# A change to a kernel

A Trainium2 kernel in Tile. Each change is traced through the code before it is run; then its result is given, and at the end why.

## The inputs

From the reference program:

~~~python
kernel_name = 'mk_flamingo_gated_d2_seqx_r4_9e6c19'
~~~

The reference program's inputs, by name, type and shape:

~~~text
x: float32 [4, 512, 256]
ctx_2048: float32 [4, 512, 512]
g_xattn: float32 [2]
g_ffn: float32 [2]
L0_xattn_w_qkv: float32 [768, 256]
L0_xattn_w_proj: float32 [256, 256]
L0_xattn_b_proj: float32 [256]
L0_ffn_Win: float32 [256, 64]
L0_ffn_bin_: float32 [64]
L0_ffn_W1: float32 [64, 16]
L0_ffn_b1: float32 [64, 16]
L0_ffn_W2: float32 [64, 16]
L0_ffn_b2: float32 [64]
L0_ffn_Wout: float32 [64, 256]
L0_ffn_bout: float32 [256]
L1_xattn_Wq: float32 [256, 1024]
L1_xattn_Wkv: float32 [512, 2048]
L1_xattn_null_kv: float32 [2, 64]
L1_xattn_Wout: float32 [1024, 256]
L1_xattn_ln_scale: float32 [256]
L1_xattn_ln_bias: float32 [256]
L1_ffn_Wg: float32 [256, 8]
L1_ffn_bg: float32 [8]
L1_ffn_W1: float32 [8, 256, 1024]
L1_ffn_W2: float32 [8, 1024, 256]
L1_ffn_W3: float32 [8, 256, 1024]
~~~

## The kernel

This version passes the check below. Parts that the changes do not touch are left out, as marked.

~~~python
from contextlib import ExitStack
import concourse.bass as bass
import concourse.tile as tile
from concourse import mybir
from concourse.masks import make_identity
from concourse._compat import with_exitstack
FP = mybir.dt.float32
FR = mybir.dt.float32r
BF = mybir.dt.bfloat16
I32 = mybir.dt.int32
AF = mybir.ActivationFunctionType
ALU = mybir.AluOpType
AX = mybir.AxisListType
PSUM = bass.MemoryType.PSUM
DRAM = bass.MemoryType.DRAM
NOSYNC = mybir.DependencyInfo(mybir.DependencyClass.NoSync, mybir.DependencyReason.DATA)
B, N, D, C = 4, 512, 256, 512
NT = B * N
NTILE = NT // 128
QT = N // 128
# ... lines 21 to 31 stand in the diff
        self.now = 0
    def step(self, s):
        return self.at.setdefault(s, ([], [], [], [], []))
    def add(self, step, fn):
        self.step(step)[3].append(fn)
    def later(self, k, fn):
        self.step(self.now + k)[4].append(fn)
    def spread(self, first, end, fns):
        for i, fn in enumerate(fns):
            self.add(first + i * (end - first) // len(fns), fn)
# ... lines 42 to 62 left out
def tile_flamingo(ctx: ExitStack, tc: tile.TileContext, a: dict, out: bass.AP):
    nc = tc.nc
    def split(hi, lo, src, eng=None):
        (eng or nc.scalar.copy)(hi, src)
        nc.vector.tensor_tensor(lo, src, hi.bitcast(FP), ALU.subtract)
    def mm3(o, lh, ll, rh, rl, first=True, last=True):
        nc.tensor.matmul(o, lh, rh, start=first, stop=False)
        nc.tensor.matmul(o, lh, rl, start=False, stop=False)
        nc.tensor.matmul(o, ll, rh, start=False, stop=last)
    const = ctx.enter_context(tc.tile_pool(name="const", bufs=1))
    ident = const.tile([128, 128], FP, name="ident")
# ... lines 74 to 88 left out
        ops = [(lambda i=i: stats(i)) for i in range(n)]
        ops.append(lambda: nc.vector.tensor_scalar(v, mv[:, :, 1], eps, None, ALU.add))
        return ops + rsqrt(y, v, t), lambda i: (mv[:, i, 0:1], y[:, i : i + 1])
    def layernorm(dsts, srcs, eps):
        ops, of = moments(srcs, eps)
        def out(i):
            nc.vector.tensor_scalar(dsts(i), srcs[i], *of(i), ALU.subtract, ALU.mult)
        return ops + [(lambda i=i: out(i)) for i in range(len(srcs))]
    def rsqrt(y, v, t):
        def tt(o, a, b):
            return lambda: nc.vector.tensor_tensor(o, a, b, ALU.mult)
# ... lines 100 to 110 left out
    nc.gpsimd.iota(iota8, [[1, 8]], base=-8, channel_multiplier=0, allow_small_or_imprecise_dtypes=True)
    row8 = const.tile([128, 8], FP, name="row8")
    nc.gpsimd.iota(row8, [[NT, 8]], base=0, channel_multiplier=0, allow_small_or_imprecise_dtypes=True)
    tokid = const.tile([128, NTILE], I32, name="tokid")
    nc.gpsimd.iota(tokid, [[128, NTILE]], base=0, channel_multiplier=1)
    tri = const.tile([128, 128], BF, name="tri")
    nc.gpsimd.memset(tri, 1.0)
    nc.gpsimd.affine_select(tri, tri, [[1, 128]], ALU.is_gt, 0.0, base=0, channel_multiplier=-1)
    onesb = const.tile([128, 128], BF, name="onesb")
# ... lines 120 to 130 stand in the diff
    p_st = psum.enter_context(tc.tile_pool(name="p_st", bufs=2, space=PSUM))
    p_av = psum.enter_context(tc.tile_pool(name="p_av", bufs=1, space=PSUM))
    dram = ctx.enter_context(tc.tile_pool(name="dram", bufs=1, space=DRAM))
    pools = ctx.enter_context(ExitStack())
    opool = ctx.enter_context(tc.tile_pool(name="ops", bufs=3))
    wbig = pools.enter_context(tc.tile_pool(name="wbig", bufs=1))
    work = pools.enter_context(tc.tile_pool(name="work", bufs=2))
# ... lines 138 to 142 left out
        scr["k0", b] = dram.tile([3, D, 2 * N], BF, name=f"k0_{b}")
# ... lines 144 to 147 left out
    xs_d = dram.tile([8 * NT + 128, XW], FP, name="xs_d")
# ... lines 149 to 151 left out
        def part(kk, c):
            split(w[:, 0, kk, c], w[:, 1, kk, c], raw[:, kk, c])
# ... lines 154 to 156 left out
    def split3(dst, src, scale, r1=None):
        nc.scalar.activation(dst[:, 0, :], src, AF.Copy, scale=scale)
        def rest():
            r = work.tile([128, N], FP, name="r1", bufs=1) if r1 is None else r1
# ... lines 161 to 166 left out
    box = {}
# ... lines 168 to 170 left out
                box["xn", b] = work.tile([128, QT, D], FP, name="xn", bufs=1)
            return box["xn", b][:, i]
        def tr(k):
            if k == 0:
                box["xnT", b] = work.tile([128, 2, 2, N], FR, name="xnT")
            xnT, xn = box["xnT", b], box["xn", b]
            pt = p_mm.tile([128, N], FP, name="mm")
            for t in range(QT):
                nc.tensor.transpose(pt[:, t * 128 : (t + 1) * 128], xn[:, t, k * 128 : (k + 1) * 128], ident)
            nc.scalar.copy(xnT[:, 0, k], pt)
            box["pt"] = pt
        def lo(k):
            xnT = box["xnT", b]
            nc.vector.tensor_tensor(xnT[:, 1, k], box["pt"], xnT[:, 0, k].bitcast(FP), ALU.subtract)
# ... lines 185 to 203 left out
            parts = box["parts"] = work.tile([128, 3, N], BF, name="st2")
# ... lines 205 to 210 left out
            ps = p_mm.tile([128, N], FP, name="mm")
# ... lines 212 to 214 left out
            parts = box["parts"] = work.tile([128, 3, N], BF, name="st2")
# ... lines 216 to 222 left out
            ps = p_mm.tile([128, D], FP, name="mm")
# ... lines 224 to 227 left out
        first = (
            [lambda: ek(0), lambda: ek(1)] + normT(b)
            + [
                lambda: qk1(0, 0), lambda: qk2(0, 0), lambda: ek1(0), lambda: ek2(0),
                lambda: qk1(1, 0), lambda: qk2(1, 0), lambda: ek1(1), lambda: ek2(1),
                lambda: qk1(0, 1), lambda: qk2(0, 1), lambda: None, lambda: None,
# ... lines 234 to 237 left out
    tmp = pools.enter_context(tc.tile_pool(name="tmp", bufs=2))
# ... lines 239 to 242 left out
    wkv = [opool.tile([128, 2, 4, N], FR, name="ops") for _ in range(2)]
    wkv += [kvw.tile([128, 2, 4, N], FR, name=f"wkv{i}") for i in range(2)]
    raws = opool.tile([128, 2, 2048], FP, name="ops")
# ... lines 246 to 248 left out
    def ctx_load(b, ks=range(4)):
# ... lines 250 to 286 left out
        ps = p_st.tile([128, N], FP, name="st")
# ... lines 288 to 317 left out
        nv = bp.tile([12, 2, 128], FP, name="bt")
# ... lines 319 to 321 left out
        nmask = bp.tile([12, 4, 128], FP, name="bt")
        nc.sync.dma_start(nmask, a["nmask"])
        def rest():
            nv3 = bp.tile([12, 3, 128], BF, name="bt")
# ... lines 326 to 336 left out
    ET = mybir.EngineType
    ordered.enter_context(tc.manual_schedule(engines={ET.PE, ET.Activation, ET.DVE, ET.Pool}))
    def weave(main, side):
        k = 0
        for i, fn in enumerate(main):
# ... lines 342 to 356 left out
    side = [lambda: nc.scalar.activation(gt, gates, AF.Tanh)] + p0 + v0
    for b in range(B):
        for g in range(4):
# ... lines 360 to 364 left out
            for k in range(4):
# ... lines 366 to 376 left out
                if b and g == 0 and k == 0:
                    ctx_part(b, 3)
                if (b, g) > (0, 2):
                    for f in side[:2]:
# ... lines 381 to 402 stand in the diff
        win = wp.tile([128, 2, 2, 64], FR, name="win")
        todo = load_split(win, bp.tile([128, 2, 64], FP, name="bt"), a["Win"])
        rep = wp.tile([128, 8, 128], FR, name="rep")
        def to_rep(i):
            rf = bp.tile([128, 4, 128], FP, name="bt")
            nc.sync.dma_start(rf, a["rep"].rearrange("p (i f) -> p i f", i=8)[:, i : i + 4])
            todo.append(lambda: nc.vector.tensor_copy(rep[:, i : i + 4], rf))
        to_rep(0)
        to_rep(4)
        w2m = load("w2m", a["w2mask"], [128, 2, 32])
        w2c = load("w2c", a["W2c"], [128, 8])
        w2b = big[:, 512:768].rearrange("p (i f) -> p i f", i=8)
        def w2(i):
            nc.vector.tensor_scalar(w2b[:, i], w2m[:, i // 4], w2c[:, i : i + 1], None, ALU.mult)
        todo += [(lambda i=i: w2(i)) for i in range(8)]
        bpr, f0 = gated("bias0", a["b_proj"], gt[:, 0:1])
        bou, f1 = gated("bias1", a["bout"], gt[:, 2:3])
        todo += [f0, f1]
        bin_ = load("bin", a["bin_"], [64, 1])
        w1c = load("w1c", a["W1c"], [128, 8])
        b1c = load("b1c", a["b1c"], [128, 8])
# ... lines 424 to 436 stand in the diff
        ops = opool.tile([98, 12 * N], BF, name="ops")
        qo = box["qo", g] = ops[:, 0 : 4 * N].rearrange("p (h n) -> p h n", h=4)
        ko = box["ko", g] = ops[:, 4 * N :].rearrange("p (h n) -> p h n", h=4)
        nc.sync.dma_start(ko[96:98].rearrange("p h (k n) -> p (h k) n", n=128), onesb[0:2, None, :].to_broadcast([2, 32, 128]))
        rows = slice(gg * 64, gg * 64 + 64)
# ... lines 442 to 453 left out
        def one(i):
            h, t, j = i // 8, i // 2 % 4, i % 2
            ps = p_s.tile([128, N], FP, name="s")
            nc.tensor.matmul(
                ps, qo[0:96, h, t * 128 : (t + 1) * 128], ko[0:96, h, j * N : (j + 1) * N], start=True, stop=True
            )
            nc.vector.tensor_reduce(m2[:, h, t, j : j + 1], ps, AX.X, ALU.max)
# ... lines 461 to 469 left out
        def turn(mn):
            mt = p_mm.tile([32, 128], FP, name="mm")
            nc.tensor.transpose(mt, mn, ident)
            mr = tmp.tile([32, 128], BF, name="mr")
            nc.scalar.copy(mr, mt)
            nc.scalar.dma_start(qo[96:98], mr)
# ... lines 476 to 479 left out
        pt = pp.tile([128, N], FP, name="pt")
# ... lines 481 to 484 left out
        pts = box["p", g, c] = []
        def one(h):
            ps = p_st.tile([128, N], FP, name="st")
            nc.tensor.matmul(ps, ko[:, h, c * 128 : (c + 1) * 128], qo[:, h, :], start=True, stop=True)
            pts.append(exp_into(ps))
        return [(lambda h=h: one(h)) for h in range(4)]
    def side_by_side(mms):
        first = mms[-1]()
        for mm in mms[:-1]:
            tc.add_manual_dep(mm().ins, first.ins.name, NOSYNC, reason="column tiles side by side")
    def av0(g, c):
        b, gg = divmod(g, 4)
        pts, v0 = box.pop(("p", g, c)), box["v0", b]
# ... lines 498 to 508 left out
        sb = bp.tile([128, N], FP, name="bt")
        nc.scalar.copy(sb, av)
        def norm():
            ot = p_mm.tile([128, QT, 4, 32], FP, name="mm")
# ... lines 513 to 529 left out
        xt = x[:, b * QT + t, :]
# ... lines 531 to 533 left out
        def tr(k):
            o = box["o", b, k]
            pt = p_mm.tile([128, N], FP, name="mm")
            for t in range(QT):
                nc.tensor.transpose(pt[:, t * 128 : (t + 1) * 128], o[:, t, :], ident)
            oT[k] = otp.tile([128, N], FP, name="ot")
            nc.scalar.copy(oT[k], pt)
        def proj(t):
            ps = p_mm.tile([128, D], FP, name="mm")
            for k in range(2):
                nc.tensor.matmul(ps, oT[k][:, t * 128 : (t + 1) * 128], wpr[:, k, :], start=k == 0, stop=k == 1)
            add_to_x(b, t, ps, gt[:, 0:1])
        return [lambda: add_bias(b, bpr), lambda: tr(0), lambda: tr(1)] + [(lambda t=t: proj(t)) for t in range(QT)]
    def ffn0(b):
        hid, lb = {}, {}
# ... lines 549 to 551 left out
            ps = p_mm.tile([64, N], FP, name="mm")
# ... lines 553 to 557 left out
            ps = p_mm.tile([128, N], FP, name="mm")
            nc.tensor.matmul(ps, rep[:, i, :], lb["ss"], start=True, stop=True)
            hid[i] = bp.tile([128, N], FP, name="bt")
# ... lines 561 to 574 left out
            ps = p_mm.tile([128, D], FP, name="mm")
# ... lines 576 to 605 left out
            ps = p_mm.tile([128, N], FP, name="mm")
# ... lines 607 to 619 left out
            ps = p_mm.tile([128, QT, H], FP, name="mm")
# ... lines 621 to 628 left out
        b, pr = divmod(p, 8)
        ops = opool.tile([98, 8, N], FR, name="ops")
# ... lines 631 to 633 left out
        rows = slice(pr * 128, pr * 128 + 128)
# ... lines 635 to 637 left out
        for dst, hi, lo, lo2, which in ((aq, qh, ql[0:32], None, 0), (bq, qh, ql[32:64], None, 0),
                                        (ak, kh, kh[0:32], None, 1), (bk, kl, kh[32:64], None, 1)):
# ... lines 640 to 647 left out
        b, pr = divmod(p, 8)
# ... lines 649 to 652 left out
        def one(i):
            h, t = i // 4, i % 4
            ps = p_s.tile([128, N], FP, name="s")
            nc.tensor.matmul(ps, aq[0:96, h, t * 128 : (t + 1) * 128], ak[0:96, h, :], start=True, stop=True)
            nc.vector.tensor_reduce(m1[:, h, t : t + 1], ps, AX.X, ALU.max)
# ... lines 658 to 669 left out
        def turn(mn):
            mt = p_mm.tile([16, 128], FP, name="mm")
            nc.tensor.transpose(mt, mn.rearrange("p l h t -> p (l h t)"), ident)
            mr = tmp.tile([16, 128], FR, name="mr1")
            nc.scalar.copy(mr, mt)
            nc.scalar.dma_start(bq[96:98].bitcast(FP), mr.bitcast(FP))
# ... lines 676 to 687 left out
            mt = p_mm.tile([48, 128], BF, name="mm")
# ... lines 689 to 698 left out
        pts = box["p1", p, c] = []
        keys = slice(c * 128, (c + 1) * 128)
        def one(h):
            ps = p_st.tile([128, N], FP, name="st")
            nc.tensor.matmul(ps, ak[0:96, h, keys], aq[0:96, h, :], start=True, stop=False)
            nc.tensor.matmul(ps, bk[:, h, keys], bq[:, h, :], start=False, stop=True)
            pts.append(exp_into(ps))
        return [lambda: one(0), lambda: one(1)]
    def av1(p, c):
        b, pr = divmod(p, 8)
        if c == 0:
            nc.tensor.matmul(av, nvb, box["np", p], start=True, stop=False)
        pts, v = box.pop(("p1", p, c)), box["v1", b, pr // 4]
        at = pr % 4 * 128
        side_by_side([
            lambda h=h: nc.tensor.matmul(
                av[h * 64 : h * 64 + 64, :], v[:, c, at + h * 64 : at + h * 64 + 64], pts[h], start=False, stop=c == 3
            )
            for h in range(2)
        ])
        for h in range(2):
# ... lines 720 to 726 stand in the diff
        def rest():
            den = p_mm.tile([128, N], FP, name="mm")
            nc.tensor.matmul(den, ndb, box["np", p], start=True, stop=False)
            side_by_side([
                lambda h=h: nc.tensor.matmul(
                    den[h * 64 : h * 64 + 64, :], ones64, box["acc", p, h], start=False, stop=True
                )
# ... lines 734 to 785 stand in the diff
        def bias():
            nc.vector.tensor_tensor(get("L", q4), lb["ps"], bg[:, None, :].to_broadcast(q4), ALU.add)
        def wide(v):
            return v[:, :, None].to_broadcast(q4)
        def top(i):
            iota = iota8[:, None, :].to_broadcast(q4)
# ... lines 792 to 797 left out
            ops = [
                lambda: nc.vector.tensor_reduce(m(), lb["L"], AX.X, ALU.max),
                lambda: nc.vector.tensor_tensor(o(), lb["L"], wide(m()), ALU.is_equal),
                lambda: nc.vector.tensor_tensor(o(), o(), iota, ALU.mult),
                lambda: nc.vector.tensor_reduce(r(), o(), AX.X, ALU.min),
                lambda: nc.vector.tensor_tensor(o(), iota, wide(r()), ALU.is_equal),
# ... lines 804 to 814 stand in the diff
                    ps[:, i + 1 :], onesb, msk[:, i : i + 1].to_broadcast([128, n - i, E]),
                    start=False, stop=i == n - 1,
                )
        def weights():
            w = [get(f"w_{i}", [128, n]) for i in range(2)]
            return [
                lambda: nc.vector.tensor_tensor(w[1], lb["m_1"], lb["m_0"], ALU.subtract),
                lambda: nc.scalar.activation(w[1], w[1], AF.Exp),
                lambda: nc.vector.tensor_scalar(w[0], w[1], 1.0, None, ALU.add),
                lambda: nc.vector.reciprocal(w[0], w[0]),
                lambda: nc.vector.tensor_tensor(w[1], w[1], w[0], ALU.mult),
            ]
# ... lines 827 to 835 left out
                lambda: nc.vector.tensor_tensor(count, count, lb["rk"][:, n], ALU.add),
# ... lines 837 to 840 left out
        def row(j, i):
            xr = lb["xr", j, i] = bp.tile([128, N], FP, name="bt")
            nc.vector.tensor_scalar(xr[:, 0:D], X[:, ts[j]], lb[f"w_{i}"][:, j : j + 1], None, ALU.mult)
            nc.vector.tensor_copy(xr[:, D : D + 1].bitcast(I32), tokid[:, b * QT + ts[j] : b * QT + ts[j] + 1])
        def send(j, i):
            nc.gpsimd.indirect_dma_start(
                out=xs_d[:, :], out_offset=bass.IndirectOffsetOnAxis(ap=lb["pi"][:, i, j : j + 1], axis=0),
                in_=lb["xr", j, i][:, 0:XW], in_offset=None,
            )
        def begin(t):
# ... lines 851 to 864 stand in the diff
        for i in range(2):
            nc.sync.dma_start(w[i], a["Wout1"][i * N : (i + 1) * N].rearrange("(k p) n -> p k n", p=128))
        box["gsc"], f0 = gated("bias0", a["ln_scale"], gt[:, 1:2])
        box["gbi"], f1 = gated("bias1", a["ln_bias"], gt[:, 1:2])
        st.later(2, f0)
# ... lines 870 to 923 stand in the diff
        def hi(self, n):
            for _ in range(min(n, len(self.todo))):
                get, eng = self.todo.pop(0)
                src, w, k = get()
                nc.scalar.copy(w[:, 0, k], src)
                def lo(eng=eng, src=src, w=w, k=k):
                    eng.tensor_tensor(w[:, 1, k], src, w[:, 0, k].bitcast(FP), ALU.subtract)
                if eng is nc.vector:
                    self.half.append(lo)
                else:
                    lo()
# ... lines 935 to 940 stand in the diff
    load_ops0(0)
    for i in range(4):
        st.add(i, lambda i=i: kv_unit(B - 1, 3, i))
    st.add(KVBG, weights0)
    st.spread(16, 100, [(lambda i=i: fill(4 * i, 4 * i + (5 if i == 31 else 4))) for i in range(32)])
# ... lines 946 to 959 left out
        at = T1 + 32 * b - 24
# ... lines 961 to 965 left out
    def core(s):
# ... lines 967 to 982 left out
        if 0 <= p < P:
            st.step(s)[2].append(lambda: av1(p, c))
            if c == 3:
                st.step(s)[2].append(lambda: fin1(p))
                if p % 8 == 7:
                    st.later(6, lambda: tails(p // 8, st.now + 1))
    st.run(core, T1 + D1 + 4 * P + 4 + SKEW1)
# ... lines 990 to 1057 stand in the diff
        return g
    def gate(g, p):
# ... lines 1060 to 1078 stand in the diff
        nc.gpsimd.indirect_dma_start(
# ... lines 1080 to 1146 stand in the diff
    f = np.float32
    m = np.arange(1024) // 16
    rep = (np.arange(128)[:, None] % 64 == m[None, :]).astype(f)
    p = np.arange(128)
    w2mask = np.stack([np.arange(32)[None, :] == 8 * r + p[:, None] // 16 for r in range(2)], 1).astype(f)
    mm = np.arange(64)
    row = (mm // 8) % 4 * 32 + mm // 32 * 8 + mm % 8
    woutp = np.zeros((128, D), f)
    woutp[row] = i["L0_ffn_Wout"]
    b2p = np.zeros((128, 1), f)
    b2p[row, 0] = i["L0_ffn_b2"]
# ... lines 1158 to 1213 left out
~~~

## The check

Each version is built for the chip and then run in the instruction-level simulator with its race detector on. The run must end, and the outputs must be finite and agree with the reference within bounds. A version can fail by a data race, a semaphore race, a deadlock, NaN or inf, wrong values, a read of memory that it has not written, or a refusal by the build. The simulator fills memory that was never written with NaN and refuses most reads of bytes that still belong to an earlier tile. Tile gives a tile its slot at its first write; tiles of one tag take their slots in the order in which the code first writes them, while other ready work may be reordered; a deadlock over slots is found when the kernel is built.

## Change 1, to the kernel above

~~~diff
--- before.py
+++ after.py
@@ -21,11 +21,14 @@
 H = 16
 E = 8
 XW = 257
-NSLOT = (2 * NT - E) // 128 + E
+NEARLY = (2 * (NT - N) - 255 * E + 255) // 256
+NPAIR = (2 * NT - 255 * E + 255) // 256
+NONE = (2 * NT + 127 * E) // 128 - 2 * NPAIR
 SKEW = 3
 SKEW1 = 2
-STOP = "x4"
 KVBG = 4
+RL = 17
+ORDER = "p" * (NPAIR - NEARLY) + "s" * NONE
 class Steps:
     def __init__(self):
         self.at = {}
@@ -120,11 +123,16 @@
     nc.gpsimd.memset(onesb, 1.0)
     count = const.tile([128, 8], FP, name="count")
     nc.vector.tensor_copy(count, row8)
-    msks = {n: const.tile([128, n + 1, E], BF, name=f"msk{n}") for n in (QT, QT // 2)}
-    for m in msks.values():
-        nc.gpsimd.memset(m, 0.0)
+    msk = const.tile([128, QT + 1, E], BF, name="msk")
+    nc.gpsimd.memset(msk, 0.0)
+    slots = const.tile([1, NONE, E], FP, name="slots")
+    nc.gpsimd.iota(slots, [[1, NONE], [0, E]], base=0, channel_multiplier=0, allow_small_or_imprecise_dtypes=True)
+    tri8 = const.tile([1, E, E], FP, name="tri8")
+    nc.gpsimd.memset(tri8, 1.0)
+    nc.gpsimd.affine_select(tri8, tri8, [[1, E], [-1, E]], ALU.is_ge, 0.0, base=0, channel_multiplier=0)
     identb = const.tile([128, 128], BF, name="identb")
     nc.vector.tensor_copy(identb, ident)
+    p_t = None
     psum = ctx.enter_context(ExitStack())
     p_mm = psum.enter_context(tc.tile_pool(name="p_mm", bufs=2, space=PSUM))
     p_s = psum.enter_context(tc.tile_pool(name="p_s", bufs=3, space=PSUM))
@@ -381,22 +389,23 @@
                         f()
                     del side[:2]
     assert not side
-    def load(name, src, shape):
-        t = wp.tile(shape, FP, name=name)
+    def load(name, src, shape, pool=None):
+        t = (pool or wp).tile(shape, FP, name=name)
         nc.sync.dma_start(t, src)
         return t
     def gated(name, src, gate):
-        t = load(name, src.partition_broadcast(128), [128, D])
+        t = load(name, src.partition_broadcast(128), [128, D], rt)
         return t, lambda: nc.vector.tensor_scalar(t, t, gate, None, ALU.mult)
     def weights0():
-        nonlocal late, wp, pp, bp, otp, wpr, win, rep, w2b, bpr, bou, bin_, w1c, b1c, b2p, wop, wg, bg
+        nonlocal late, rt, wp, pp, bp, otp, wpr, win, rep, w2b, bpr, bou, bin_, w1c, b1c, b2p, wop, wg, bg
         nonlocal ones64, nkb
         kv.close()
         pp = pools.enter_context(tc.tile_pool(name="pp", bufs=9))
         wp = pools.enter_context(tc.tile_pool(name="wsmall", bufs=1))
-        bp = pools.enter_context(tc.tile_pool(name="bp", bufs=7))
+        bp = ctx.enter_context(tc.tile_pool(name="bp", bufs=7, side="right"))
+        late = ctx.enter_context(tc.tile_pool(name="late", bufs=1, side="right"))
+        rt = ctx.enter_context(tc.tile_pool(name="rt", bufs=1, side="right"))
         otp = pools.enter_context(tc.tile_pool(name="ot", bufs=9))
-        late = pools.enter_context(tc.tile_pool(name="late", bufs=1))
         big = wp.tile([128, 1024], FP, name="big")
         wpr = big[:, 0:512].rearrange("p (k n) -> p k n", k=2)
         nc.sync.dma_start(wpr, a["w_projT"].rearrange("(k p) n -> p k n", p=128))
@@ -424,13 +433,13 @@
         b2p = load("b2p", a["b2p"], [128, 1])
         wop = big[:, 768:1024]
         nc.sync.dma_start(wop, a["Woutp"])
-        wg = load("wg", a["Wg"].rearrange("(k p) n -> p k n", p=128), [128, 2, 8])
-        bg = load("bg", a["bg"].partition_broadcast(128), [128, 8])
+        wg = load("wg", a["Wg"].rearrange("(k p) n -> p k n", p=128), [128, 2, 8], rt)
+        bg = load("bg", a["bg"].partition_broadcast(128), [128, 8], rt)
         ones64 = wp.tile([128, 64], FP, name="ones64")
         nc.gpsimd.memset(ones64, 1.0)
         nkb = load("nkb", a["null_kv"][0].partition_broadcast(128), [128, 64])
         st.spread(st.now + 8, st.now + 24, todo + [null_value])
-    late = wp = pp = bp = otp = wpr = win = rep = w2b = bpr = bou = None
+    late = rt = wp = pp = bp = otp = wpr = win = rep = w2b = bpr = bou = None
     bin_ = w1c = b1c = b2p = wop = wg = bg = ones64 = nkb = None
     def load_ops0(g):
         b, gg = divmod(g, 4)
@@ -720,7 +729,8 @@
             if c == 0:
                 box["acc", p, h] = pts[h]
             else:
-                nc.gpsimd.tensor_tensor(acc := box["acc", p, h], acc, pts[h], ALU.add)
+                eng = nc.vector if p == P - 1 and h else nc.gpsimd
+                eng.tensor_tensor(acc := box["acc", p, h], acc, pts[h], ALU.add)
     def fin1(p):
         avs = bp.tile([128, N], FP, name="bt")
         nc.scalar.copy(avs, av)
@@ -734,52 +744,67 @@
                 for h in range(2)
             ])
             o = box["o1", p] = otp.tile([128, N], FP, name="ot")
+            cs = [slice(i * 128, i * 128 + 128) for i in range(4)]
+            if p == P - 1:
+                for c in cs:
+                    nc.vector.reciprocal(o[:, c], den[:, c])
+                    nc.gpsimd.tensor_tensor(o[:, c], avs[:, c], o[:, c], ALU.mult)
+                return
             nc.scalar.copy(o, den)
-            for i in range(4):
-                c = slice(i * 128, i * 128 + 128)
+            for i, c in enumerate(cs):
                 st.add(st.now + 1 + i // 2, lambda c=c: nc.vector.reciprocal(o[:, c], o[:, c]))
             st.later(3, lambda: nc.gpsimd.tensor_tensor(o, avs, o, ALU.mult))
-        st.later(2, rest)
-    def tail1(b, ts):
+        st.later(0 if p == P - 1 else 2, rest)
+    def tail1(b):
         y = box["y", b]
-        ys, xs = [y[:, t] for t in ts], [x[:, b * QT + t, :] for t in ts]
-        def proj(t, k0):
-            if k0 == 0:
-                box["ps"] = p_mm.tile([128, D], FP, name="mm")
-            for k in range(k0, k0 + 4):
+        ys, xs = [y[:, t] for t in range(QT)], [x[:, b * QT + t, :] for t in range(QT)]
+        def proj(t, ks):
+            if 0 in ks:
+                if b < B - 1:
+                    ps = p_mm.tile([128, D], FP, name="mm")
+                else:
+                    ps = (p_s if t else p_st).tile([128, D], FP, name="s" if t else "st")
+                box["ps", t] = ps
+            for k in ks:
                 nc.tensor.matmul(
-                    box["ps"], box["o1", b * 8 + k][:, t * 128 : (t + 1) * 128], box["wo1"][k // 4][:, k % 4],
-                    start=k == 0, stop=k == 7,
+                    box["ps", t], box["o1", b * 8 + k][:, t * 128 : (t + 1) * 128],
+                    box["wo1"][k // 4][:, k % 4], start=k == 0, stop=k == 7,
                 )
-            if k0:
-                nc.scalar.copy(y[:, t], box["ps"])
+            if 7 in ks:
+                nc.scalar.copy(y[:, t], box["ps", t])
         norm, of = moments(ys, 1e-6)
         def centre(i):
             nc.vector.scalar_tensor_tensor(ys[i], ys[i], of(i)[0], box["gsc"], ALU.subtract, ALU.mult)
         def add(i):
             nc.vector.scalar_tensor_tensor(xs[i], ys[i], of(i)[1], xs[i], ALU.mult, ALU.add)
-        n = range(len(ts))
+        n = range(QT)
+        if b < B - 1:
+            projs = [(lambda t=t, k=k: proj(t, range(k, k + 4))) for t in n for k in (0, 4)]
+        else:
+            projs = [(lambda t=t, ks=ks: proj(t, ks)) for ks in (range(7), [7]) for t in n]
         return (
-            [(lambda t=t, k=k: proj(t, k)) for t in ts for k in (0, 4)],
+            projs,
             [(lambda i=i: nc.gpsimd.tensor_tensor(xs[i], xs[i], box["gbi"], ALU.add)) for i in n],
-            norm[: len(ts)] + [(lambda i=i: centre(i)) for i in n] + norm[len(ts) :] + [(lambda i=i: add(i)) for i in n],
+            norm[:QT] + [(lambda i=i: centre(i)) for i in n] + norm[QT:] + [(lambda i=i: add(i)) for i in n],
         )
-    def route(b, ts, X):
-        n = len(ts)
+    def route(b, X):
+        n, ts = QT, range(QT)
         q4 = [128, n, E]
         lb = {}
         def get(name, shape, dtype=FP):
             if name not in lb:
-                lb[name] = tmp.tile(shape, dtype, name=f"{name}{n}", bufs=1 if n == QT else 2)
+                lb[name] = rt.tile(shape, dtype, name=name)
             return lb[name]
+        def scratch(shape):
+            return (p_t.tile(shape, FP, name="t") if p_t else p_mm.tile(shape, FP, name="mm"))
         def tr(k):
-            pt = p_mm.tile([128, n, 128], FP, name="mm")
+            pt = scratch([128, n, 128])
             for i, t in enumerate(ts):
                 nc.tensor.transpose(pt[:, i], X[:, t, k * 128 : (k + 1) * 128], ident)
             xt = lb["XT", k] = bp.tile([128, n, 128], FP, name="bt")
             nc.scalar.copy(xt, pt)
         def logits():
-            ps = lb["ps"] = p_mm.tile(q4, FP, name="mm")
+            ps = lb["ps"] = scratch(q4)
             for i in range(n):
                 for k in range(2):
                     nc.tensor.matmul(ps[:, i], lb["XT", k][:, i], wg[:, k], start=k == 0, stop=k == 1)
@@ -804,11 +829,10 @@
                 lambda: nc.vector.scalar_tensor_tensor(lb["L"], o(), -3.0e38, lb["L"], ALU.mult, ALU.add),
             ]
             return ops[: 6 - i]
-        msk = msks[n]
         def chosen():
             nc.vector.tensor_tensor(msk[:, 0:n], lb["o"][:, 0], lb["o"][:, 1], ALU.add)
         def rank():
-            ps = lb["rk"] = p_mm.tile([128, n + 1, E], FP, name="mm")
+            ps = lb["rk"] = scratch([128, n + 1, E])
             nc.tensor.matmul(ps, tri, msk, start=True, stop=False)
             for i in range(n):
                 nc.tensor.matmul(
@@ -851,14 +875,81 @@
             xt = x[:, b * QT + t, :]
             nc.vector.scalar_tensor_tensor(xt, X[:, t], gt[:, 3:4], xt, ALU.mult, ALU.add)
             nc.sync.dma_start(out[(b * QT + t) * 128 : (b * QT + t + 1) * 128, :], xt)
-        sends = []
-        for j in range(n):
-            for i in range(2):
-                sends += [lambda j=j, i=i: row(j, i), lambda j=j, i=i: send(j, i)]
+        return {
+            "norm": layernorm(lambda i: X[:, i], [x[:, b * QT + t, :] for t in ts], 1e-5),
+            "logits": [lambda: tr(0), lambda: tr(1), logits, bias],
+            "top": top(0) + top(1) + [chosen],
+            "place": [rank] + weights() + place(),
+            "sends": [f for j in ts for i in range(2) for f in (lambda j=j, i=i: row(j, i), lambda j=j, i=i: send(j, i))],
+            "begin": [(lambda t=t: begin(t)) for t in ts],
+        }
+    def assign(tag, counts, base, unit, k, dummy=False):
+        s8 = [1, k, E]
+        idx = rt.tile([1, 2, k], I32, name=f"idx{tag}")
+        sf = rt.tile([1, 2, k], FP, name=f"sf{tag}")
+        end, beg, took = (rt.tile([1, E], FP, name=f"{n}{tag}") for n in ("end", "beg", "took"))
+        after, inn, si = (rt.tile([1, NONE, E], FP, name=n)[:, 0:k] for n in ("after", "inn", "si"))
+        m = rt.tile([1, E, E], FP, name="m")
+        slot = slots[:, 0:k]
+        def wide(v):
+            return v[:, None, :].to_broadcast(s8)
+        def tt(o, a, b, op):
+            return lambda: nc.vector.tensor_tensor(o, a, b, op)
+        def total(o, a):
+            return lambda: nc.vector.tensor_reduce(o, a, AX.X, ALU.add)
+        return idx, took, [
+            tt(m, tri8, counts[:, None, :].to_broadcast([1, E, E]), ALU.mult),
+            total(end, m),
+            tt(after, slot, wide(end), ALU.is_ge),
+            tt(beg, end, counts, ALU.subtract),
+            tt(inn, slot, wide(beg), ALU.is_ge),
+            tt(si, slot, wide(beg), ALU.subtract),
+            tt(inn, inn, after, ALU.subtract),
+            lambda: nc.vector.tensor_scalar(si, si, float(unit), None, ALU.mult),
+            total(sf[:, 0], after),
+            tt(si, si, wide(base), ALU.add),
+            lambda: nc.vector.tensor_scalar(sf[:, 0], sf[:, 0], float(E - 1), None, ALU.min),
+            tt(si, si, inn, ALU.mult),
+            lambda: nc.vector.tensor_scalar(took, beg, -1.0, float(k), ALU.mult, ALU.add),
+            total(sf[:, 1], si),
+            lambda: nc.vector.scalar_tensor_tensor(took, took, 0.0, counts, ALU.max, ALU.min),
+        ] + ([
+            lambda: nc.vector.scalar_tensor_tensor(
+                sf[:, 1], after[:, :, E - 1], float(E * NT), sf[:, 1], ALU.mult, ALU.add
+            )
+        ] if dummy else []) + [lambda: nc.vector.tensor_copy(idx, sf)]
+    def whole(o, n, add, bits):
+        i = rt.tile([1, E], I32, name="whole")
+        return [
+            lambda: nc.vector.tensor_scalar(o, n, float(add), None, ALU.add),
+            lambda: nc.vector.tensor_copy(i, o),
+            lambda: nc.vector.tensor_scalar(i, i, bits, None, ALU.arith_shift_right),
+            lambda: nc.vector.tensor_copy(o, i),
+        ]
+    def e_tile(name):
+        return rt.tile([1, E], FP, name=name)
+    def rows_of(n):
+        return lambda: nc.vector.tensor_tensor(n, count[0:1], row8[0:1], ALU.subtract)
+    def beyond(o, n, by, base=None):
+        base = row8[0:1] if base is None else base
+        return lambda: nc.vector.scalar_tensor_tensor(o, n, float(by), base, ALU.mult, ALU.add)
+    def assign_early():
+        n, pairs = e_tile("n"), e_tile("pairs")
+        idx, took, ops = assign("e", pairs, row8[0:1], 256, NEARLY)
+        box["early"] = idx, took
+        return [rows_of(n)] + whole(pairs, n, 0, 8) + ops
+    def assign_rest():
+        n, pairs, ones, base1, base2 = (e_tile(f) for f in ("n", "pairs", "ones", "base1", "base2"))
+        _, took1 = box["early"]
+        box["pairs"], took2, ops1 = assign("p", pairs, base1, 256, NPAIR - NEARLY)
+        box["ones"], _, ops2 = assign("s", ones, base2, 128, NONE, True)
         return (
-            layernorm(lambda i: X[:, ts[i]], [x[:, b * QT + t, :] for t in ts], 1e-5)
-            + [lambda: tr(0), lambda: tr(1), logits, bias] + top(0) + top(1) + [chosen, rank]
-            + weights() + place() + sends + [(lambda t=t: begin(t)) for t in ts]
+            [rows_of(n)] + whole(pairs, n, 0, 8)
+            + [beyond(pairs, took1, -1.0, pairs), beyond(base1, took1, 256)] + ops1
+            + whole(ones, n, 127, 7)
+            + [
+                beyond(ones, took1, -2.0, ones), beyond(base2, took2, 256, base1), beyond(ones, took2, -2.0, ones)
+            ] + ops2
         )
     def weights2():
         w = box["wo1"] = [wp.tile([128, 4, D], FP, name=n) for n in ("big", "rep")]
@@ -870,54 +961,79 @@
         st.later(2, f1)
     def tail1_first(b):
         box["y", b] = late.tile([128, QT, D], FP, name="late")
+    def route_of(b):
+        return route(b, late.tile([128, QT, D], FP, name="late"))
     def tails(b, s):
         tail1_first(b)
-        if b < B - 1:
-            pr, bi, no = tail1(b, range(QT))
-            st.spread(s, s + 7, bi + pr + no)
-            st.add(
-                s + 7,
-                lambda: st.spread(s + 8, s + 21, route(b, range(QT), late.tile([128, QT, D], FP, name="late"))),
+        pr, bi, no = tail1(b)
+        if b == B - 1:
+            box["tail"] = no
+            first_expert(s)
+            st.spread(s, s + 4, bi + pr)
+            return
+        st.spread(s, s + 7, bi + pr + no)
+        def then():
+            r = route_of(b)
+            st.spread(s + 8, s + RL, r["norm"] + r["logits"] + r["top"] + r["place"])
+            st.spread(s + RL, s + RL + 8, r["sends"])
+            st.spread(s + RL, s + RL + 8, r["begin"])
+            if b == B - 2:
+                st.spread(s + RL + 1, s + RL + 5, assign_early())
+        st.add(s + 7, then)
+    KIND = "e" * NEARLY + ORDER
+    assert KIND.count("p") == NPAIR - NEARLY and KIND.count("s") == NONE
+    raw_e, parts = {}, {}
+    def raw_of(w, i):
+        at = w % 2 * 3 + i
+        return raw_e[at // 2][:, at % 2]
+    def index(w, i, most):
+        kind = KIND[w]
+        j = KIND[:w].count(kind)
+        idx = box["early"][0] if kind == "e" else box["pairs" if kind == "p" else "ones"]
+        return nc.sync.value_load(idx[0:1, i, j : j + 1], min_val=0, max_val=most)
+    def weights(w, which):
+        e = index(w, 0, E - 1)
+        for i in which:
+            name, n = (("W1", 1024), ("W3", 1024), ("W2", D))[i]
+            nc.sync.dma_start(
+                raw_of(w, i).rearrange("p (k n) -> p k n", n=n),
+                a[name][bass.ds(e, 1)].rearrange("e (k p) n -> p (e k) n", p=128),
             )
-            return
-        first = opool.tile([128, 2, 2, 2, N], FR, name="ops")
-        for i in range(2):
-            parts[0, i, 0] = first[:, i]
-        for i in range(2):
-            raw_e[i] = opool.tile([128, 2, 2048], FP, name="ops")
-        for i in range(3):
-            load_expert(0, i, slice(0, 1))
-        sp = Splits()
-        sp.todo = [(p, nc.gpsimd) for p, _ in pieces13(0, 0)]
-        st.spread(s, s + 4, [lambda: sp.hi(1) for _ in range(4)])
-        X = work.tile([128, QT, D], FP, name="xn", bufs=1)
-        (pr, bi, no), (pr2, bi2, no2) = (tail1(b, [2 * i, 2 * i + 1]) for i in range(2))
-        r1, r2 = (route(b, [2 * i, 2 * i + 1], X) for i in range(2))
-        st.spread(s, s + 4, bi + bi2 + pr + no + pr2)
-        def both(u, v):
-            return [f for i in range(max(len(u), len(v))) for f in u[i : i + 1] + v[i : i + 1]]
-        st.spread(s + 4, s + 8, both(r1[: len(no2)], no2) + both(r1[len(no2) :], r2))
-    raw_e, parts = {}, {}
-    def raw_of(s, i):
-        at = s % 2 * 3 + i
-        return raw_e[at // 2][:, at % 2]
-    def load_expert(s, i, e):
-        name, n = (("W1", 1024), ("W3", 1024), ("W2", D))[i]
-        nc.sync.dma_start(
-            raw_of(s, i).rearrange("p (k n) -> p k n", n=n), a[name][e].rearrange("e (k p) n -> p (e k) n", p=128)
-        )
-    def part(s, i, j):
-        if (s, i, j) not in parts:
-            parts[s, i, j] = wsp.tile([128, 2, 2, N], FR, name="w2" if i == 2 else "w13", bufs=3 if i == 2 else 6)
-        return parts[s, i, j]
-    def piece(s, i, j, k):
-        src = raw_of(s, i)
+    def rows(w, pool, name, **kw):
+        n = 1 if KIND[w] == "s" else 2
+        r0 = index(w, 1, E * NT if n == 1 else E * NT - 256)
+        xt = [pool.tile([128, XW], FP, name=name, **kw) for _ in range(n)]
+        for i in range(n):
+            nc.sync.dma_start(xt[i], xs_d[bass.ds(r0 + i * 128, 128), :])
+        return xt
+    def x_in(xt, psum, pname, pool, name, **kw):
+        n = len(xt) * 128
+        pt = psum.tile([128, 2, n], FP, name=pname)
+        xT = [pool.tile([128, 2, n], FR, name=name.format(k), **kw) for k in range(2)]
+        for k in range(2):
+            for i, t in enumerate(xt):
+                nc.tensor.transpose(pt[:, k, i * 128 : i * 128 + 128], t[:, k * 128 : (k + 1) * 128], ident)
+        for k in range(2):
+            split(xT[k][:, 0], xT[k][:, 1], pt[:, k])
+        return xT
+    def part(w, i, j):
+        if i == 2 and w % 2:
+            if "odd" not in box:
+                box["odd"] = opool.tile([128, 2, 2, 2, N], FR, name="ops")
+            return box["odd"][:, j]
+        if (w, i, j) not in parts:
+            parts[w, i, j] = wsp.tile([128, 2, 2, N], FR, name="w2" if i == 2 else "w13", bufs=2 if i == 2 else 6)
+        return parts[w, i, j]
+    def piece(w, i, j, k):
+        src = raw_of(w, i)
         at = (2 * j + k) * N if i == 2 else k * 1024 + j * N
-        return src[:, at : at + N], part(s, i, j), k
-    def pieces13(s, j):
-        return [(lambda i=i, k=k: piece(s, i, j, k), nc.vector) for i in range(2) for k in range(2)]
-    def pieces2(s):
-        return [(lambda j=j, k=k: piece(s, 2, j, k), nc.gpsimd) for j in range(2) for k in range(2)]
+        return src[:, at : at + N], part(w, i, j), k
+    def pieces13(w, j):
+        if w == len(KIND):
+            return []
+        return [(lambda i=i, k=k: piece(w, i, j, k), nc.vector) for i in range(2) for k in range(2)]
+    def pieces2(w):
+        return [(lambda j=j, k=k: piece(w, 2, j, k), nc.gpsimd) for j in range(2) for k in range(2)]
     class Splits:
         def __init__(self):
             self.todo, self.half = [], []
@@ -935,6 +1051,21 @@
         def lo(self, n):
             for _ in range(min(n, len(self.half))):
                 self.half.pop(0)()
+    def first_expert(s):
+        first = opool.tile([128, 2, 2, 2, N], FR, name="ops")
+        for i in range(2):
+            parts[0, i, 0] = first[:, i]
+        for i in range(2):
+            raw_e[i] = opool.tile([128, 2, 2048], FP, name="ops")
+        box["xt0"] = rows(0, bp, "bt")
+        weights(0, range(3))
+        weights(1, range(1))
+        sp = Splits()
+        sp.todo = [(p, nc.gpsimd) for p, _ in pieces13(0, 0)]
+        st.spread(s, s + 3, [lambda: sp.hi(1) for _ in range(4)])
+        def xT():
+            box["xT0"] = x_in(box["xt0"], p_mm, "mm", bp, "bt")
+        st.add(s, xT)
     st = Steps()
     G, P = 4 * B, 8 * B
     T1 = 8 * G
@@ -990,68 +1121,20 @@
     ordered.close()
     pools.close()
     psum.close()
-    slot = ctx.enter_context(tc.tile_pool(name="slot", bufs=1))
     wsp = ctx.enter_context(tc.tile_pool(name="wsp", bufs=1))
     hp = ctx.enter_context(tc.tile_pool(name="hp", bufs=2))
     p_h = ctx.enter_context(tc.tile_pool(name="p_h", bufs=4, space=PSUM))
     p_t = ctx.enter_context(tc.tile_pool(name="p_t", bufs=2, space=PSUM))
     p_y = ctx.enter_context(tc.tile_pool(name="p_y", bufs=2, space=PSUM))
-    s8 = [1, NSLOT, E]
-    tl = slot.tile([1, E], FP, name="tl")
-    ti = slot.tile([1, E], I32, name="ti")
-    end = slot.tile([1, E], FP, name="end")
-    beg = slot.tile([1, E], FP, name="beg")
-    nc.vector.tensor_tensor(tl, count[0:1], row8[0:1], ALU.subtract)
-    nc.vector.tensor_scalar(tl, tl, 1.0, 127.0, ALU.max, ALU.add)
-    nc.vector.tensor_copy(ti, tl)
-    nc.vector.tensor_scalar(ti, ti, 7, None, ALU.arith_shift_right)
-    nc.vector.tensor_copy(tl, ti)
-    nc.vector.tensor_copy(end, tl)
-    for e in range(1, E):
-        nc.vector.tensor_tensor(end[:, e : e + 1], end[:, e : e + 1], end[:, e - 1 : e], ALU.add)
-    nc.vector.tensor_tensor(beg, end, tl, ALU.subtract)
-    si = slot.tile(s8, FP, name="si")
-    nc.gpsimd.iota(si, [[1, NSLOT], [0, E]], base=0, channel_multiplier=0, allow_small_or_imprecise_dtypes=True)
-    after = slot.tile(s8, FP, name="after")
-    inn = slot.tile(s8, FP, name="inn")
-    nc.vector.tensor_tensor(after, si, end[:, None, :].to_broadcast(s8), ALU.is_ge)
-    nc.vector.tensor_tensor(inn, si, beg[:, None, :].to_broadcast(s8), ALU.is_ge)
-    nc.vector.tensor_tensor(inn, inn, after, ALU.subtract)
-    nc.vector.tensor_tensor(si, si, beg[:, None, :].to_broadcast(s8), ALU.subtract)
-    nc.vector.tensor_scalar(si, si, 128.0, None, ALU.mult)
-    nc.vector.tensor_tensor(si, si, row8[0:1, None, :].to_broadcast(s8), ALU.add)
-    nc.vector.tensor_tensor(si, si, inn, ALU.mult)
-    sf = slot.tile([1, 2, NSLOT], FP, name="sf")
-    nc.vector.tensor_reduce(sf[:, 0], after, AX.X, ALU.add)
-    nc.vector.tensor_scalar(sf[:, 0], sf[:, 0], float(E - 1), None, ALU.min)
-    nc.vector.tensor_reduce(sf[:, 1], si, AX.X, ALU.add)
-    nc.vector.scalar_tensor_tensor(
-        sf[:, 1], after[:, :, E - 1], float(E * NT), sf[:, 1], ALU.mult, ALU.add
-    )
-    sidx = slot.tile([1, 2, NSLOT], I32, name="sidx")
-    nc.vector.tensor_copy(sidx, sf)
-    def rows(s):
-        r0 = nc.sync.value_load(sidx[0:1, 1, s : s + 1], min_val=0, max_val=E * NT)
-        xt = hp.tile([128, XW], FP, name="xt", bufs=5)
-        nc.sync.dma_start(xt, xs_d[bass.ds(r0, 128), :])
-        return xt
     raw_e[2] = wsp.tile([128, 2, 2048], FP, name="raw")
-    def weights(s, which):
-        e = nc.sync.value_load(sidx[0:1, 0, s : s + 1], min_val=0, max_val=E - 1)
-        for i in which:
-            load_expert(s, i, bass.ds(e, 1))
-    def x_in(xt):
-        pt = p_t.tile([128, 2, 128], FP, name="t")
-        for k in range(2):
-            nc.tensor.transpose(pt[:, k], xt[:, k * 128 : (k + 1) * 128], ident)
-        xT = hp.tile([128, 2, 2, 128], FR, name="xT")
-        split(xT[:, 0], xT[:, 1], pt)
-        return xT
-    def up(xT, w):
-        p = p_h.tile([128, N], FP, name="h")
-        for k in range(2):
-            mm3(p, xT[:, 0, k], xT[:, 1, k], w[:, 0, k], w[:, 1, k], k == 0, k == 1)
-        return p
+    sp = Splits()
+    tail = []
+    def tick():
+        while tail:
+            fn = tail.pop(0)
+            if fn is None:
+                return
+            fn()
     def silu(p):
         g = hp.tile([128, N], FP, name="g")
         nc.scalar.activation(g, p, AF.Silu)
@@ -1060,19 +1143,6 @@
         h = hp.tile([128, N], FP, name="hh")
         nc.vector.tensor_tensor(h, g, p, ALU.mult)
         return h
-    def turn(h):
-        pt = p_t.tile([128, 4, 128], FP, name="t")
-        for i in range(4):
-            nc.tensor.transpose(pt[:, i], h[:, i * 128 : (i + 1) * 128], ident)
-        hT = hp.tile([128, 2, 4, 128], FR, name="hT")
-        return pt, hT
-    def down(y, hT, w2, j):
-        w2 = w2.rearrange("p l k (i n) -> p l (k i) n", n=D)
-        for i in range(4):
-            for l in range(2):
-                nc.tensor.matmul(y, hT[:, 0, i], w2[:, l, i], start=j == 0 and i == 0 and l == 0, stop=False)
-        for i in range(4):
-            nc.tensor.matmul(y, hT[:, 1, i], w2[:, 0, i], start=False, stop=j == 1 and i == 3)
     def finish(y, xt):
         ys = hp.tile([128, D], FP, name="ys")
         nc.scalar.activation(ys, y, AF.Copy, scale=gt[:, 3:4])
@@ -1080,67 +1150,151 @@
             out=out[:, :], out_offset=bass.IndirectOffsetOnAxis(ap=xt[:, D : D + 1].bitcast(I32), axis=0),
             in_=ys, in_offset=None, compute_op=ALU.add,
         )
+    def pair(w, xt, xT, prev, nxt):
+        ps, hTs, ys = {}, {}, []
+        def up(i):
+            ps[i] = [p_h.tile([128, 2, 256], FP, name="h") for _ in range(2)]
+            for v in range(2):
+                m = part(w, v, i // 2)
+                for c in range(2):
+                    cols = slice((2 * i + c) % 4 * 128, (2 * i + c) % 4 * 128 + 128)
+                    for k in range(2):
+                        mm3(
+                            ps[i][v][:, c], m[:, 0, k, cols], m[:, 1, k, cols], xT[k][:, 0], xT[k][:, 1],
+                            k == 0, k == 1,
+                        )
+        def mid(i):
+            p1, p3 = (p.rearrange("p c n -> p (c n)") for p in ps.pop(i))
+            h = gate(silu(p1), p3)
+            hTs[i] = hp.tile([128, 2, 2, 256], FR, name="hT")
+            hT = hTs[i].rearrange("p l c n -> p l (c n)")
+            split(hT[:, 0], hT[:, 1], h)
+        def down(i):
+            if i == 0:
+                ys.extend(p_y.tile([128, D], FP, name="y") for _ in range(2))
+            hT, w2 = hTs.pop(i), part(w, 2, i // 2).rearrange("p l k (i n) -> p l (k i) n", n=D)
+            for t in range(2):
+                for c in range(2):
+                    h, m = hT[:, :, c, t * 128 : t * 128 + 128], w2[:, :, (2 * i + c) % 4]
+                    mm3(ys[t], h[:, 0], h[:, 1], m[:, 0], m[:, 1], i == 0 and c == 0, i == 3 and c == 1)
+        def end():
+            down(3)
+            for t in range(2):
+                finish(ys[t], xt[t])
+        up(0)
+        prev[0]()
+        sp.hi(2)
+        tick()
+        mid(0)
+        tick()
+        up(1)
+        prev[1]()
+        tick()
+        sp.hi(3)
+        mid(1)
+        down(0)
+        sp.lo(1)
+        tick()
+        up(2)
+        sp.hi(3)
+        mid(2)
+        xT = nxt()
+        down(1)
+        sp.lo(3)
+        tick()
+        up(3)
+        sp.hi(4)
+        mid(3)
+        down(2)
+        sp.lo(4)
+        tick()
+        return xT, (lambda: None, end)
+    def one(w, xt, xT, prev, nxt):
+        def up(v, j):
+            p, m = p_h.tile([128, N], FP, name="h"), part(w, v, j)
+            for k in range(2):
+                mm3(p, xT[k][:, 0], xT[k][:, 1], m[:, 0, k], m[:, 1, k], k == 0, k == 1)
+            return p
+        def turn(h):
+            pt = p_t.tile([128, 4, 128], FP, name="t")
+            for i in range(4):
+                nc.tensor.transpose(pt[:, i], h[:, i * 128 : (i + 1) * 128], ident)
+            return pt, hp.tile([128, 2, 4, 128], FR, name="hT")
+        def down(j, hT):
+            if j == 0:
+                box["yy"] = p_y.tile([128, D], FP, name="y")
+            y, w2 = box["yy"], part(w, 2, j).rearrange("p l k (i n) -> p l (k i) n", n=D)
+            for i in range(4):
+                for l in range(2):
+                    nc.tensor.matmul(y, hT[:, 0, i], w2[:, l, i], start=j == 0 and i == 0 and l == 0, stop=False)
+            for i in range(4):
+                nc.tensor.matmul(y, hT[:, 1, i], w2[:, 0, i], start=False, stop=j == 1 and i == 3)
+            return y
+        p1 = up(0, 0)
+        sp.hi(2)
+        sp.lo(2)
+        prev[0]()
+        g0 = silu(p1)
+        p3 = up(1, 0)
+        sp.hi(4)
+        h0 = gate(g0, p3)
+        sp.lo(3)
+        prev[1]()
+        p1 = up(0, 1)
+        sp.hi(1)
+        pt, hT = turn(h0)
+        g1 = silu(p1)
+        sp.lo(1)
+        split(hT[:, 0], hT[:, 1], pt)
+        nxT = nxt()
+        p3 = up(1, 1)
+        sp.hi(5)
+        h1 = gate(g1, p3)
+        sp.lo(5)
+        y = down(0, hT)
+        last = {}
+        def first():
+            last["pt"], last["hT"] = pt, hT = turn(h1)
+            split(hT[:, 0], hT[:, 1], pt)
+        def second():
+            down(1, last["hT"])
+            finish(y, xt[0])
+        return nxT, (first, second)
     AHEAD = 2
-    xts = {}
-    weights(1, range(3))
-    for s in range(AHEAD + 1):
-        xts[s] = rows(s)
-    sp = Splits()
-    prev = None
-    with tc.manual_schedule(engines={ET.PE, ET.Activation, ET.DVE, ET.SP}):
+    W = len(KIND)
+    xts = {0: box["xt0"]}
+    with tc.manual_schedule(engines={ET.PE, ET.Activation, ET.DVE, ET.Pool, ET.SP}):
+        weights(1, [1, 2])
+        for w in range(1, AHEAD + 1):
+            xts[w] = rows(w, hp, "xt", bufs=8)
+        r = route_of(B - 1)
+        no = box["tail"]
+        tail += no[:QT] + [None] + no[QT : 2 * QT + 12] + [None] + no[2 * QT + 12 :] + r["norm"][:QT] + [None]
+        tail += r["norm"][QT:] + [None, None] + r["logits"] + [None] + r["top"] + [None] + r["place"] + [None]
+        tail += assign_rest() + [None]
+        for i in range(0, 16, 2):
+            tail += r["sends"][i : i + 2] + [None]
+        tail += r["begin"]
         sp.todo = pieces13(0, 1)
-        sp.hi(4)
-        sp.lo(4)
-        weights(2, range(2))
-        xT = x_in(xts[0])
-        for s in range(NSLOT + 1):
-            live = s < NSLOT
-            if live:
-                sp.todo += pieces2(s)
-                if s + 1 < NSLOT:
-                    sp.todo += pieces13(s + 1, 0) + pieces13(s + 1, 1)
-                p1 = up(xT, part(s, 0, 0))
-                sp.hi(2)
-                sp.lo(2)
-            if prev:
-                py, ph, pxt, pw2 = prev
-                pt, hT = turn(ph)
-            if live:
-                g0 = silu(p1)
-            if prev:
-                split(hT[:, 0], hT[:, 1], pt)
-            if live:
-                p3 = up(xT, part(s, 1, 0))
+        xT, prev = box["xT0"], (lambda: None, lambda: None)
+        for w in range(W):
+            def nxt():
+                return x_in(xts[w + 1], p_t, "t", hp, "xT{}") if w + 1 < W else None
+            sp.todo += pieces2(w) + pieces13(w + 1, 0) + pieces13(w + 1, 1)
+            if w == 0:
                 sp.hi(4)
-                h0 = gate(g0, p3)
-                sp.lo(3)
-            if prev:
-                down(py, hT, pw2, 1)
-                finish(py, pxt)
-            if not live:
-                break
-            p1 = up(xT, part(s, 0, 1))
-            sp.hi(1)
-            pt, hT = turn(h0)
-            g1 = silu(p1)
-            sp.lo(1)
-            split(hT[:, 0], hT[:, 1], pt)
-            nxT = x_in(xts[s + 1]) if s + 1 < NSLOT else None
-            p3 = up(xT, part(s, 1, 1))
-            sp.hi(5)
-            h1 = gate(g1, p3)
-            sp.lo(5)
-            y = p_y.tile([128, D], FP, name="y")
-            down(y, hT, part(s, 2, 0), 0)
-            prev = y, h1, xts[s], part(s, 2, 1)
-            xT = nxT
-            n = s + AHEAD + 1
-            if n < NSLOT:
-                xts[n] = rows(n)
-            if s + 2 < NSLOT:
-                weights(s + 2, [2])
-            if s + 3 < NSLOT:
-                weights(s + 3, range(2))
+                sp.lo(4)
+                weights(2, range(2))
+            xT, prev = (one if KIND[w] == "s" else pair)(w, xts[w], xT, prev, nxt)
+            if w + AHEAD + 1 < W:
+                xts[w + AHEAD + 1] = rows(w + AHEAD + 1, hp, "xt", bufs=8)
+            if w + 2 < W:
+                weights(w + 2, [2])
+            if w + 3 < W:
+                weights(w + 3, range(2))
+        prev[0]()
+        prev[1]()
+        assert not tail
 def layout(inputs):
     import numpy as np
     i = {k: np.asarray(v) for k, v in inputs.items()}
~~~

### Trace

1. Hunks in order.
   - Constants: `NSLOT` becomes `NEARLY`, `NPAIR`, `NONE`; `RL` and `ORDER` are new.
   - One `msk`; new `slots` and `tri8` in const; `p_t = None`.
   - `bp`, `late`, `rt` become right-side pools of `ctx`; `bias0/1`, `wg`, `bg` move to `rt`.
   - `av1`/`fin1`: the last `p` uses VectorE for some adds and ends at `later(0)`.
   - `tail1`: last-batch sums go to `p_s`/`p_st`. `route` returns a dict. `assign*` builds slot indices.
   - `tails`, `first_expert`, `part` (`odd` in `opool`, `w2` bufs=2).
   - Final phase: `pair`, `one`, `tick`, `xt` bufs=8, Pool under manual order.

2. Do the slot counts cover every routing? `NEARLY` = (3072−2040+255)//256 = 5. `NPAIR` = 2311//256 = 9. `NONE` = 5112//128 − 18 = 21. With 4096 rows over 8 experts, full 256-row pairs number at least (4096−2040)/256 = 8.03, so 9; with 3072 rows at least 5. Blocks of 128 are at most 39, less 18 is 21. `KIND` has 5+4+21 = 30 entries and covers 39 blocks, as the old `NSLOT` did.

3. Index arithmetic. `tri8` keeps 1 where out−in ≥ 0, so `end` is the inclusive cumulative sum and `beg` is `end` minus `counts`. `took` = min(max(k−beg,0),counts). Early pairs start at `row8`; the rest start at `row8 + 256*took1`; the singles add `256*took2`. Singles number ceil(n/128) − 2·took1 − 2·took2, never negative. Only "s" can overrun, and `dummy` sends it to row 16384. `xs_d` has 16512 rows, so 16384+128 fits. A pair ends at most at 16384, by `E * NT - 256`. All operands are SBUF rows on partition 0, and the shift is on an I32 tile as before.

4. Are the "p" indices and batch 3's rows traced before their readers? A pair calls `tick()` six times. Tail segments: three through `r["norm"][:QT]`, then the norm rest, an empty one, logits, top, place, `assign_rest`, eight of sends, then begin: 3+1+1+1+1+1+1+8+1 = 18. Trips w=0,1,2 are all "e", giving 18 ticks. The first "p" reads are `rows(5)` and `weights(5, range(2))`, at the end of w=2. The fit is exact: sends finish on tick 17 and begin on tick 18.

5. Could an early pair add into `out` before batch 3's base is written? Early indices come from `count` after batch 2, since `assign_early` follows that batch's place list. So w=0 and w=1 hold tokens of batches 0–2 only. Batch 3's base is issued in w=2, and the first pair that may hold batch 3 is w=5. Program order is therefore the right order to keep.

6. Weight splits in `pair`: hi 2+3+3+4 = 12 against 4+8 pieces; lo 1+3+4 = 8 against 8 vector halves. `pieces2` j=0 precedes `down(0)`, and j=1 precedes `down(2)`. In `one`: hi 2+4+1+5 = 12; the halves arrive as 0, 2, 1, 5 and drain under lo 2, 3, 1, 5. At w=0, `sp.hi(4)` and `sp.lo(4)` finish `pieces13(0, 1)` before `weights(2, range(2))` overwrites that raw block.

7. Can slots deadlock?
   - `ops`: `first`, `raw_e[0]`, `raw_e[1]` fill three. `odd` is first written in w=1 and needs `first`, whose last read is w=0's `up(1)`.
   - `w13`: w=0 takes two and w=1 four. Tiles of w=2 reuse w=0's, read by its `up(3)`, then w=1's j=0 tiles, read by `up(1)` before the last `hi(4)`.
   - `w2` (2): w=2 j=1 reuses w=0's, read by `end` in w=1.
   - `xt` (8): w=1..4 fill eight by the end of w=1; `rows(5)` reuses w=1's pair, finished in w=2's `prev[1]`.
   - `hT` (2): `down(0)` precedes `mid(2)`, `down(1)` precedes `mid(3)`, and `end` precedes the next `mid(1)`.
   - `bt` (7): `xt0` and `xT0` hold four. The `XT` tiles come at tick 6, after `up(3)` has freed `xT0`; `xt0` goes in w=1's `prev[1]`.
   - `late` (1): `y` is last read by `add` in segment 3; `X` is first written in segment 4.

   Each freeing access is traced before the write needing the slot.

8. PSUM. Last-batch `proj` opens four sums, one in `p_st` and three in `p_s`, each in its own bank, so `start` in one cannot clear another's bits. In `up`, the two `c` groups share a bank but c=0 has stopped before c=1 starts; the Trainium skill's PSUM page says `first_mm` clears bits, not data. The final phase uses 4+2+2 = 8 banks. `scratch` takes `p_t` after rebinding, and its tiles are read within their own segment. Last `rest`: VectorE reads `den`, while Pool touches only `avs` and `o`, both SBUF, as that page's ban on GpSimd in PSUM requires.

9. Pair mathematics. `ps` is 128 features × 256 tokens. Feature block 2i+c selects `(2*i+c)%4` of part j=i//2; W2's part j holds blocks 4j..4j+3 in `(k i)` order, which matches. `h` is K=128 by 128 tokens, so `ys[t]` is tokens by 256. In `one`, `second` uses `box["yy"]` before the next `down(0)` replaces it.

10. Pools closed before use? `tail` runs after `pools.close()`. `y`, `X`, the `get` tiles, `gsc`, `wg`, `bg` and `bt` now lie in `ctx` pools, and `o1` and `wo1` are finished with. The pool from which `moments` takes its statistics is in a left-out part (74–88), so this stays open. Likewise `later(0)` depends on left-out `Steps.run`; `core` adds to list [2] of the same step, and [4] comes later if lists run in order.

11. Space in the last phase: `wsp` 48+16+16 = 80 KiB, `opool` 48, `hp` about 34, `bp` 14, `late` 4, plus `rt` and const. Const is only partly printed, so no exact total can be formed. The old layout had 8 KiB more in `w2`. This remains a moderate risk.

12. Weighing: no printed line yields a fault. The riskiest access is `rows(5)` reading `idxp` and batch 3's rows; the `tail +=` lines close it with exactly 18 ticks by the end of w=2. The residual risk is a build refusal from the unseen `moments` pool or the space total. The forecast is that the version passes.

Verdict before the run: it passes the check (chance of passing: 73 in 100).

### Result

The version was refused by the build.

~~~text
AssertionError: matmul output free dimension mismatch: expected 128 (rhs free dimension), but got 256
  line 1288, in tile_flamingo: xT, prev = (one if KIND[w] == "s" else pair)(w, xts[w], xT, prev, nxt)
  line 1205, in pair: up(3)
  line 1162, in up: mm3(
  line 72, in mm3: nc.tensor.matmul(o, lh, rh, start=first, stop=False)
~~~

## Trying a fix

The message says a matmul's output has 256 columns while its `rhs` has 128. It comes from `mm3` in `up(3)` of `pair`. The output `ps[i][v][:, c]` always has 256 columns. The `rhs` is `xT[k][:, 0]`, and `up` is a closure that reads `xT` when called. The change's line `xT = nxt()` stands between `up(2)` and `up(3)`, so `up(3)` reads the next trip's tokens. `x_in` makes those 128 wide when the next trip is an "s", which first happens at w=8. On earlier pairs both are 256 wide, so the slip builds silently and would give wrong values. The repair must keep the current operand through `up(3)` and still return the next one. A separate name does both without moving the transposes. `one` already does this with `nxT`, so it needs no mending.

~~~diff
--- before.py
+++ after.py
@@ -1199,5 +1199,5 @@
         sp.hi(3)
         mid(2)
-        xT = nxt()
+        nxT = nxt()
         down(1)
         sp.lo(3)
@@ -1209,5 +1209,5 @@
         sp.lo(4)
         tick()
-        return xT, (lambda: None, end)
+        return nxT, (lambda: None, end)
     def one(w, xt, xT, prev, nxt):
         def up(v, j):
~~~

All four `up` calls of a pair now read its own 256 columns, and the next trip receives `nxT`. The current `xT` lives until `up(3)` beside the next one, which the two slots of each `xT{}` tag in `hp` hold. At w=0 it lies in `bp`, and the `XT` tiles come only at the sixth tick. The refusal stopped the build before any `one` trip, so a slot, space or value fault may still be hidden. Chance of passing: 72 in 100.

The patched version was refused by the build.

~~~text
ValueError: Not enough space for pool "ot" with 18 kb per partition, max_allocated=0 in MemoryType.SB. There was 15.1875 kb per partition left
  Pool allocated at kernel.py:408
  line 1365, in kernel: tile_flamingo(tc, aps, o)
~~~

### A second try, on top of the first

The run shows that the first fault is gone; another one that it hid now shows. Pool "ot" needs nine 2 KiB tiles, 18 KiB, and 15.1875 KiB remain: 2880 bytes are lacking. The change put all tiles of `assign` in `rt`, which is open beside "ot". `after`, `inn` and `si` take 672 bytes each by `NONE` = 21, and `slots` in `const` another 672, though `assign_early` needs 5 entries. Its "p" and "s" tiles are used only after `pools.close()`. In 32-byte units, narrowing the three saves 1536 bytes, narrowing `slots` 512, moving the "p" and "s" tiles 640 and `ones`, `base1`, `base2` 96; `inn` on the bytes of `m`, dead by then, saves 160. That is 2944. A pool opened in the last phase supplies the rest, whereas fewer "ot" slots would endanger the eight live `o1` tiles.

~~~diff
--- before.py
+++ after.py
@@ -126,6 +126,6 @@
     msk = const.tile([128, QT + 1, E], BF, name="msk")
     nc.gpsimd.memset(msk, 0.0)
-    slots = const.tile([1, NONE, E], FP, name="slots")
-    nc.gpsimd.iota(slots, [[1, NONE], [0, E]], base=0, channel_multiplier=0, allow_small_or_imprecise_dtypes=True)
+    slots = const.tile([1, NEARLY, E], FP, name="slots")
+    nc.gpsimd.iota(slots, [[1, NEARLY], [0, E]], base=0, channel_multiplier=0, allow_small_or_imprecise_dtypes=True)
     tri8 = const.tile([1, E, E], FP, name="tri8")
     nc.gpsimd.memset(tri8, 1.0)
@@ -406,4 +406,5 @@
         late = ctx.enter_context(tc.tile_pool(name="late", bufs=1, side="right"))
         rt = ctx.enter_context(tc.tile_pool(name="rt", bufs=1, side="right"))
+        box["assign"] = rt, slots
         otp = pools.enter_context(tc.tile_pool(name="ot", bufs=9))
         big = wp.tile([128, 1024], FP, name="big")
@@ -886,10 +887,12 @@
     def assign(tag, counts, base, unit, k, dummy=False):
         s8 = [1, k, E]
-        idx = rt.tile([1, 2, k], I32, name=f"idx{tag}")
-        sf = rt.tile([1, 2, k], FP, name=f"sf{tag}")
-        end, beg, took = (rt.tile([1, E], FP, name=f"{n}{tag}") for n in ("end", "beg", "took"))
-        after, inn, si = (rt.tile([1, NONE, E], FP, name=n)[:, 0:k] for n in ("after", "inn", "si"))
-        m = rt.tile([1, E, E], FP, name="m")
-        slot = slots[:, 0:k]
+        pool, numbers = box["assign"]
+        idx = pool.tile([1, 2, k], I32, name=f"idx{tag}")
+        sf = pool.tile([1, 2, k], FP, name=f"sf{tag}")
+        end, beg, took = (pool.tile([1, E], FP, name=f"{n}{tag}") for n in ("end", "beg", "took"))
+        after, si = (pool.tile([1, k, E], FP, name=n) for n in ("after", "si"))
+        both = pool.tile([1, max(k, E), E], FP, name="m")
+        m, inn = both[:, 0:E], both[:, 0:k]
+        slot = numbers[:, 0:k]
         def wide(v):
             return v[:, None, :].to_broadcast(s8)
@@ -920,5 +923,5 @@
         ] if dummy else []) + [lambda: nc.vector.tensor_copy(idx, sf)]
     def whole(o, n, add, bits):
-        i = rt.tile([1, E], I32, name="whole")
+        i = box["assign"][0].tile([1, E], I32, name="whole")
         return [
             lambda: nc.vector.tensor_scalar(o, n, float(add), None, ALU.add),
@@ -928,5 +931,5 @@
         ]
     def e_tile(name):
-        return rt.tile([1, E], FP, name=name)
+        return box["assign"][0].tile([1, E], FP, name=name)
     def rows_of(n):
         return lambda: nc.vector.tensor_tensor(n, count[0:1], row8[0:1], ALU.subtract)
@@ -1122,4 +1125,8 @@
     pools.close()
     psum.close()
+    rest_pool = ctx.enter_context(tc.tile_pool(name="rest", bufs=1))
+    slots_all = rest_pool.tile([1, NONE, E], FP, name="slots_all")
+    nc.gpsimd.iota(slots_all, [[1, NONE], [0, E]], base=0, channel_multiplier=0, allow_small_or_imprecise_dtypes=True)
+    box["assign"] = rest_pool, slots_all
     wsp = ctx.enter_context(tc.tile_pool(name="wsp", bufs=1))
     hp = ctx.enter_context(tc.tile_pool(name="hp", bufs=2))
~~~

The patch frees 2944 bytes against 2880 lacking, so "ot" should fit with 64 to spare, if tiles are padded to 32 bytes. `inn` is first written after `end` has been summed from `m`, and the index arithmetic is unchanged. The last phase grows by under 1 KiB, beside `wsp` with 80 KiB and `hp` with about 34, and its total rests partly on left-out lines. A refusal there, or a race or wrong value not yet reached, remains possible. Chance of passing: 60 in 100.

The patched version passed the check.

The pass confirms that `nxT` closes the width fault and that the smaller tiles let every pool fit; the byte figures were tested only in sum, no hunk of the second patch was run alone, and nothing ran on a chip. The patch cures both faults. It adds no dependency by hand and keeps the whole change, at the price of a second slot-number tile and one more pool. `inn` now waits for the read of `m`, which stands earlier in VectorE's order anyway. Storing `tri8`, which holds 0 and 1, in bf16 would save 128 bytes more; that was not run.

## Why change 1 failed

Two rules decide. A nested Python function reads the enclosing variable as it stands at the call, which follows from the code; before the change no nested function read the trip's tokens, since `up` took `xT` as an argument and the next operand was named `nxT`.

The second comes from the build's message: pools open together must fit in a partition together. A tile in `rt`, a right-side pool of `ctx`, therefore takes room from "ot" even if it is first written after "ot" has closed. Before the change the slot tiles lay in the pool "slot", opened only after `pools.close()`.

That the earlier pairs would have given wrong values was not run.

On a chip. The build refuses this version, so no program exists and nothing reaches a chip.

The trace in hindsight. Step 9 fell short, which makes step 12's "no printed line yields a fault" false. It took `xT` as the block's own for all four calls of `up`; no step asked what the name holds at each call. Walking `pair` by hand at its last trip would have shown it.

Step 7 is also false where it says `up(3)` "has freed `xT0`": in the failing version `xT0` is last read in `up(2)` at w=0. The order it wanted still holds, as tick 6 comes later, and in the patched version the sentence is true.

Step 11 named space as a risk but added up the last phase alone. The room ran out earlier, when `rt` and "ot" are both open, and the 21-entry tiles in `rt` were printed. Step 12 did keep the space total as a residual risk. The pass also closes step 10's open point on the pool of `moments`. The counts of steps 4 and 6 recount correctly.

To carry over. When a change puts a stage in nested functions that read an enclosing variable, check every rebinding of that variable between their calls. Run the trip where the next item has another shape, here the last pair before the first single. When tiles move to a pool that lives longer, add up every phase in which that pool is open.
